# A change to a kernel

A Trainium2 kernel in raw Bass. Each change is traced through the code before it is run; then its result is given, and at the end why.

## The inputs

The reference program's inputs, by name, type and shape:

~~~text
x: float32 [16, 128, 256]
ctx_2048: float32 [16, 128, 256]
mask_BxSx4224_bf0: bool [16, 128, 528]
L0_xattn_wq: float32 [256, 256]
L0_xattn_wk: float32 [256, 256]
L0_xattn_wv: float32 [256, 256]
L0_xattn_wo: float32 [256, 256]
L0_ffn_wa: float32 [256, 16]
L0_ffn_rg: float32 [16, 256, 128]
L0_ffn_rgb: float32 [16, 128]
L0_ffn_rw1: float32 [16, 256, 128]
L0_ffn_rb1: float32 [16, 128]
L0_ffn_rw2: float32 [16, 128, 256]
L0_ffn_rb2: float32 [16, 256]
L0_ffn_sg: float32 [2, 256, 128]
L0_ffn_sgb: float32 [2, 128]
L0_ffn_sw1: float32 [2, 256, 128]
L0_ffn_sb1: float32 [2, 128]
L0_ffn_sw2: float32 [2, 128, 256]
L0_ffn_sb2: float32 [2, 256]
L1_xattn_Wq: float32 [128, 128]
L1_xattn_bq: float32 [128]
L1_xattn_Wk: float32 [32, 128]
L1_xattn_bk: float32 [32]
L1_xattn_Wv: float32 [32, 128]
L1_xattn_bv: float32 [32]
L1_xattn_Wo: float32 [128, 128]
L1_xattn_bo: float32 [128]
L1_ffn_W_up: float32 [1024, 256]
L1_ffn_W_gate: float32 [1024, 256]
L1_ffn_W_down: float32 [256, 1024]
~~~

## The kernel

This version passes the check below. Parts that the changes do not touch are left out, as marked.

~~~python
from contextlib import ExitStack
import numpy as np
import concourse.bass as bass
from concourse import mybir
ALU = mybir.AluOpType
ACT = mybir.ActivationFunctionType
AX = mybir.AxisListType
F32 = mybir.dt.float32
BF16 = mybir.dt.bfloat16
F16 = mybir.dt.float16
U32 = mybir.dt.uint32
I32 = mybir.dt.int32
P = 128
B = 16
D = 256
DB = D // P
GB = 4
NG = B // GB
TOK = GB * P
E = 16
ES = 18
F = 128
DE = 1024
EB = DE // P
H = 16
KV = 4
HD = P // H
T = D
TERMS = 3
ROWS = 48
X_SCALE = 1024.0
SPLIT_TOP = 8192.0
TINY = 1e-12
LN_EPS = 1e-5
QUANT_EPS = 1e-8
THIRDS = 3
ET = ES // THIRDS
CHUNKS = 3 * THIRDS
EW = 6 * D
BLOCKS = 2 * B + E
PAIRS = BLOCKS // 2
SLOTS = BLOCKS * P
SHARED_FIRST = B
UNITS = [("shared", n // 2, n % 2) for n in range(SHARED_FIRST)]
UNITS += [("routed", n, 0) for n in range(PAIRS)]
LAST_ROUTED = SHARED_FIRST + PAIRS - 1
LOADS = [u for u in UNITS if u[0] == "routed" or u[2] == 0]
XT_SLOTS = 6
WS_SLOTS = 4
YO_SLOTS = 3
def load_of(i):
    kind, n, _ = UNITS[i]
    return LOADS.index((kind, n, 0))
SHARED_UNIT = {(n, e): i for i, (kind, n, e) in enumerate(UNITS) if kind == "shared"}
LAST_USER = {load_of(i): i for i in range(len(UNITS))}
ABS_AT = {3: 0, 24: 1, 36: 2}
QUANT_AT = {7: 0, 26: 1, 39: 2}
PAIRS_C = GB // 2
SPG = PAIRS_C * KV
DVE_SPLITS = (0, 1, 3)
# ... lines 61 to 67 stand in the diff
        room = 0 if pauses(s) else STEPS if s > STEPS else min(2, max(0, s - 2 - t))
        at.append(list(range(t, min(t + room, STEPS))))
        t += len(at[-1])
    return at
def front():
    p = [("rows0", 0), ("xt", 0), ("q", 0), ("rows0", 1), ("mags", 0), ("k", 0), ("mags", 1), ("mags", 2), ("s", 0), ("mags", 3)]
    mags = {(0, "v"): (4,), (0, "pt"): (5, 6), (0, "q"): (7, 8)}
    high = {(0, "kv1"): (0,), (1, "pt"): (1,), (1, "k"): (2,), (1, "gates"): (3,), (2, "pt"): (4,), (2, "k"): (5,), (2, "gates"): (6,),
            (3, "pt"): (7,), (3, "route"): (8,)}
    for g in range(NG):
        later = [("xt", g + 1)] if g + 1 < NG else []
        later += [("v", g), ("pt", g)]
        later += [("q", g + 1)] if g + 1 < NG else []
        later += [("rank", g - 2)] if g >= 2 else []
        later += [("xt2", g - 1)] if g else []
        later += [("at", g)]
        later += [("k", g + 1)] if g + 1 < NG else []
        later += [("scales",)] if g == 0 else []
        later += [("route", g - 1)] if g else []
        later += [("o", g)]
        later += [("rows0", g + 2)] if g + 2 < NG else []
        later += [("s", g + 1)] if g + 1 < NG else []
        later += [("rows1", g), ("kv1", g)]
        later += [("gates", g - 1)] if g else []
        for piece in later:
            p += [piece] + [("mags", n) for n in mags.get((g, piece[0]), ())] + [("high", n) for n in high.get((g, piece[0]), ())]
    return p
def experts():
    among = {0: [("route", 3), ("gates", 3)], 2: [("rank", 3), ("turned",), ("total",)], 3: [("starts",)],
             4: [("blocks",)]}
    for g in range(NG):
        among[7 + g] = [("bias2", g)]
    for i, n in ABS_AT.items():
        among.setdefault(i, []).append(("abs", n))
    for i, n in QUANT_AT.items():
        among.setdefault(i, []).append(("quant", n))
    among[0] += [("keys", 0)]
    among[3] += [("allsum", 0)]
    among[8] += [("raw", 1)]
    among[25] = [("allsum", 1)]
    among[27] = [("raw", 2)]
    among[37] = [("allsum", 2)]
    p = [("hidden", 0), ("split", 0), ("hidden", 1), ("split", 1), ("rank", 2), ("xt2", 3)]
    for i in range(len(UNITS)):
        p += [("down", i)]
        if i + 2 < len(UNITS):
            p += [("hidden", i + 2)]
        p += [("evict", i)]
        if i + 2 < len(UNITS):
            p += [("split", i + 2)]
        p += among.get(i, [])
    p += [("gather", 0), ("combine", 0), ("combine", 1), ("rows2", 0), ("gather", 1), ("q1", 0), ("q1", 1), ("q1r", 0), ("q1r", 1),
          ("combine", 2), ("combine", 3), ("rows2", 1), ("q1", 2), ("q1", 3), ("q1r", 2), ("q1r", 3), ("gather", 2), ("gather", 3)]
    return p
def around(s):
    g, o = divmod(s, SPG)
    side = [[], [], [], []]
    if g + 1 < NG:
        t = GB * (g + 1)
        if o == 1:
            for n in range(GB):
                side[n] += [("combine", t + n)]
            side[2] += [("rows2", t // 2)]
        if o == 2:
            side[0] += [("rows2", t // 2 + 1)]
        if o == 3:
            side[0] += [("keys", g + 1)]
            side[1] += [("q1", t)]
            side[2] += [("q1r", t)]
            side[3] += [("q1", t + 1)]
        if o == 4:
            side[0] += [("q1r", t + 1)]
            side[1] += [("q1", t + 2)]
            side[2] += [("q1r", t + 2)]
            side[3] += [("q1", t + 3)]
        if o == 5:
            side[0] += [("q1r", t + 3)]
            side[3] += [("gather", 2 * g + 4), ("gather", 2 * g + 5)] if g + 2 < NG else []
    if g:
        n = 2 * (g - 1)
        if o == 0:
            side[3] += [("inv", n)]
        if o == 1:
            side[3] += [("nd", n)]
        if o == 2 and g < NG:
            side[1] += [("o1", n)]
            side[2] += [("o1s", n)]
        if o == 4:
            side[1] += [("inv", n + 1)]
        if o == 5:
            side[1] += [("nd", n + 1)]
        if o == 6:
            side[1] += [("o1", n + 1)]
            side[2] += [("o1s", n + 1)]
            side[3] += [("rows4", g - 1)]
    if pauses(s):
        if o:
            e = EB * (g - 1)
            side[0] += [("xt4", g - 1)]
            side[1] += [("ffn", e)]
            side[2] += [("ffn", e + 1), ("prod", e), ("ffn", e + 2)]
            side[3] += [("prod", e + 1), ("ffn", e + 3), ("prod", e + 2)]
        else:
            e = EB * (g - 2)
            side[0] += [("ffn", e + 4), ("prod", e + 3), ("ffn", e + 5)]
            side[1] += [("prod", e + 4), ("ffn", e + 6), ("prod", e + 5)]
            side[2] += [("ffn", e + 7), ("prod", e + 6), ("prod", e + 7)]
            side[3] += [("down4", 2 * g - 4), ("down4", 2 * g - 3), ("down4s", g - 2)]
    return side
def attention():
    p, flushed, last = [], set(), -1
    for s, steps in enumerate(scores()):
        going, side = s < STEPS, around(s)
        tiles = [(t, k) for t in steps for k in range(4)]
        each = len(tiles) // 4
        for n in range(4):
            if n == 1 and s % 2 == 0 and 0 < s <= STEPS:
                p += [("mt", s // 2 - 1)]
            if going:
                p += [("max", KV * s + n)]
            for t, k in tiles[each * n:each * n + each]:
                behind = t > 0 and t - 1 not in flushed
                if behind and k % 2 == 0:
                    p += [("pv", 2 * (t - 1) + k // 2)]
                p += [("st", 4 * t + k)]
                if behind and k == 2:
                    p += [("take", t - 1)]
                last = t
            if pauses(s) and n < 2 and last not in flushed:
                p += [("pv", 2 * last + n)]
                if n:
                    p += [("take", last)]
                    flushed.add(last)
            p += side[n]
# ... lines 202 to 210 stand in the diff
    for n in range(e + EB + 1, e + 2 * EB):
        p += [("ffn", n), ("prod", n - 1)]
    p += [("prod", e + 2 * EB - 1), ("down4", 2 * g), ("down4", 2 * g + 1), ("down4s", g)]
    return p
PIECES = front() + experts() + attention()
BANKS = 8
RINGS = {"main": (0, 1, 2, 3, 4, 5, 6), "max": (0, 1, 2), "st": (3, 4, 5, 6), "pv": (7,)}
def tiles_of(piece):
    what, *n = piece
    n = n[0] if n else 0
    two = [2 * n, 2 * n + 1]
    if what in ("xt", "q", "k", "v", "pt", "at", "xt2"):
        return [(what, m, "main", 1, 1) for m in two]
    if what in ("s", "o"):
        return [(what, m, "main", 1, 2) for m in two]
    if what in ("route", "rank", "turned", "total"):
        return [(what, n, "main", 1, 1)]
    if what == "starts":
        return [(what, n, "main", 1, 2)]
    if what == "blocks":
        return [(what, n, "main", 1, 2)]
    if what == "kv1":
        return [("k1", n, "main", 1, 2), ("v1", n, "main", 1, 1)]
    if what == "hidden":
        parts = 2 if UNITS[n][0] == "routed" else 1
        return [("gate", n, "main", 1, parts), ("up", n, "main", 1, parts)]
    if what == "down":
        return [("down" if UNITS[n][0] == "shared" else "downr", n, "main", 1, 1)]
    if what == "bias2":
        return [("ct", n, "main", 1, 1)] + [("bias2", m, "main", 1, 1) for m in two]
    if what == "q1":
        return [("q1", n, "max", 1, 2)]
    if what == "mt":
        return [("mt", n, "max", 1, 2)]
    if what == "max":
        return [("smax", m, "max", 1, 1) for m in two]
    if what == "st":
        return [("st", n, "st", 2, 1)]
    if what == "pv":
        return [("pv", n // 2, "pv", 1, 1)] if n % 2 == 0 else []
    if what == "o1":
        return [("o1", n, "max", 1, 1)]
    if what == "xt4":
        return [("xt4", m, "st", 1, 1) for m in two]
    if what == "ffn":
        return [("up4", n, "st", 1, 1), ("gate4", n, "st", 1, 1)]
    if what == "down4":
        return [("down4", n, "st", 1, 2)]
    return []
class Ring:
    def __init__(self):
        self.bank, self.full, self.empty, self.parts, self.after, self.counter = {}, {}, {}, {}, {}, {}
        owner, at, filled, emptied = {}, dict.fromkeys(RINGS, 0), {}, {}
        for piece in PIECES:
            for stage, n, ring, size, parts in tiles_of(piece):
                banks = [RINGS[ring][(at[ring] + b) % len(RINGS[ring])] for b in range(size)]
                at[ring] += size
                counter = self.counter[stage] = "tiles" if ring == "main" else stage
                filled[counter] = filled.get(counter, 0) + 1
                emptied[stage] = emptied.get(stage, 0) + parts
                self.bank[stage, n], self.parts[stage, n] = banks[0], parts
                self.full[stage, n], self.empty[stage, n] = filled[counter], emptied[stage]
# ... lines 273 to 280 left out
def rope_tables():
    inv = (np.float32(1.0) / np.float32(10000.0) ** (np.arange(0, HD, 2, dtype=np.float32) / np.float32(HD)))
    freq = np.arange(T, dtype=np.float32)[:, None] * inv.astype(np.float32)[None, :]
# ... lines 284 to 288 left out
    return np.ascontiguousarray(np.stack(q + k, axis=1))
def build(nc, a):
    with ExitStack() as ctx:
# ... lines 292 to 336 left out
        cum = sb("cum", [P, NG + 1, E], BF16)
# ... lines 338 to 348 left out
        mhi, mlo = sb("mhi", [32, 4, P], BF16), sb("mlo", [32, 4, P], BF16)
# ... lines 350 to 354 left out
        RW = sb("RW", [P, ES * EW // 2])
# ... lines 356 to 382 left out
        inv = sb("inv", [P, PAIRS_C, 64])
        num, den = (part(RS, 2048 + 1024 * k, 1024).rearrange("p (b k) -> p b k", b=GB) for k in range(2))
        U = [part(r, at, 2048).rearrange("p (h i k) -> p h i k", i=2, h=KV) for r, at in ((RS, 4096), (wqkvo, 0))]
        hlo = part(RS, 6144, 2048, F16).rearrange("p (e k) -> p e k", e=EB)
# ... lines 387 to 392 left out
        QS = [part(r, at, 4096, BF16).rearrange("p (b h k) -> p b h k", b=PAIRS_C, h=H) for r, at in ((xrow, 0), (RW, 4096))]
# ... lines 394 to 396 left out
        hhi = part(RW, 10240, 2048, F16).rearrange("p (e k) -> p e k", e=EB)
# ... lines 398 to 402 left out
        kd = nc.dram_tensor("k_scratch", [NG, TERMS, GB, HD, KV, T], BF16, kind="Internal").ap()
# ... lines 404 to 406 left out
        emptied = {st: sem(f"emptied_{st}") for st in RING.stages}
        x_in, ctx_in, ctxT_in = sems("x_in", NG), sems("ctx_in", 2), sems("ctxT_in", 2)
# ... lines 409 to 420 left out
        k_stored, xd_stored = sems("k_stored", NG), sems("xd_stored", NG)
# ... lines 422 to 432 left out
        m_stacked = sems("m_stacked", 4)
# ... lines 434 to 444 left out
        def empty(stage, n, done=None):
            return emptied[stage], RING.empty[stage, n] - (0 if done is None else RING.parts[stage, n] - done)
        def norm(n, g, count=1):
            return (n // 2 * NG + g) * count
# ... lines 449 to 451 left out
        def split_queries(eng, n):
            g, j = divmod(n, GB)
# ... lines 454 to 469 left out
        def _(sp):
# ... lines 471 to 479 left out
            def load_chunk(c):
                third, m = divmod(c, 3)
# ... lines 482 to 526 left out
            def at(g):
                if g + 2 < NG:
# ... lines 529 to 542 left out
            def kv1(g):
                if g == NG - 1:
# ... lines 545 to 547 left out
                if g + 2 < NG:
# ... lines 549 to 560 left out
            def evict(i):
# ... lines 562 to 566 left out
            def keys(g):
                sp.wait_ge(k_stored[g], 16)
                if g >= 2:
                    sp.wait_ge(*full("st", 4 * (SPG * (g - 1) - 1) + 3))
# ... lines 571 to 574 left out
                for i in range(2):
                    for r, term in enumerate((0, 0, 0, 1, 1, 2)):
                        sp.dma_start(KS[g % 2][64 * i + 8 * r:64 * i + 8 * r + 8, :, :, :].rearrange("d b h k -> d b (h k)"),
                                     kd[g, term].rearrange("(b i) d h k -> i d b (h k)", i=2)[i]).then_inc(k_stacked, 16)
            def q1(n):
                g, j = divmod(n, GB)
                i, p = j % 2, j // 2
                sp.wait_ge(q_split[i], n // 2 + 1)
                if g >= 2:
                    sp.wait_ge(*full("st", 4 * (SPG * (g - 1) - 1) + 3))
                if g:
                    sp.wait_ge(*full("smax", 64 * (g - 1) + 32 * p))
                if n == 0:
                    for k in range(NG):
                        sp.wait_ge(xd_stored[k], 16)
                if g == 0:
                    for r, term in enumerate((0, 1, 2, 0, 1, 0)):
                        at = 64 * i + HD * r
                        sp.dma_start(QS[0][at:at + HD, p, :, :].rearrange("r h k -> r (h k)"), qsplit[:, j, term, :])\
# ... lines 594 to 599 left out
            def stacked_queries(n):
                g, j = divmod(n, GB)
# ... lines 602 to 604 left out
                for r0, count in ((0, 3), (3, 2), (5, 1)):
                    at = 64 * i + HD * r0
                    sp.dma_start(QS[g % 2][at:at + HD * count, p, :, :].rearrange("r h k -> r (h k)"), flat[0:HD * count])\
                        .then_inc(q_stacked[j], 16)
            def take(t):
                if t % KV != KV - 1:
                    return
                g, p = divmod(t // KV, PAIRS_C)
                sp.wait_ge(*empty("pv", t))
                for q in range(KV):
                    sp.dma_start(inv[32 * q:32 * q + 32, p, :], U[p][32 * q + HD:32 * q + HD + 1, :, :, :].rearrange("r h i k -> r (h i k)"))\
                        .then_inc(sums_in[p], 16)
                if g:
                    sp.wait_ge(*full("o1", 2 * (g - 1) + p))
# ... lines 619 to 621 left out
            def inverses(n):
                g, p = divmod(n, PAIRS_C)
                sp.wait_ge(den_inv, n + 1)
                sp.dma_start(ud[n].rearrange("q h i (c k) -> (q h i c) k", k=64), inv[:, p, :]).then_inc(inv_stored, 16)
# ... lines 626 to 634 left out
            does = dict(at=at, kv1=kv1, down=down, evict=evict, keys=keys, q1r=q1, take=take, inv=inverses, down4s=down4)
# ... lines 636 to 638 left out
            sp.wait_ge(stored, 16 * NG)
        @block.gpsimd
        def _(pool):
# ... lines 642 to 688 left out
                pool.wait_ge(k_step, 3 * g + 3)
                pool.tensor_tensor(terms[:, 2, :], kres, terms[:, 1, :], ALU.subtract).then_inc(k_split, 1)
            def scales():
                pool.wait_ge(mags_done, 12)
                pool.partition_all_reduce(mags_all[:], mags6[:], P, bass.bass_isa.ReduceOp.max).then_inc(mags_full, 1)
            def high(n):
                c = CHUNK_ORDER[n]
                third, m = divmod(c, 3)
                for h in range(2):
                    experts = slice(third * ET + 3 * h, third * ET + 3 * h + 3)
                    pool.wait_ge(w_high, 2 * n + h + 1)
                    pool.tensor_tensor(W_parts[:, experts, m, 1, :], scaled[:, h, :, :], W_parts[:, experts, m, 0, :], ALU.subtract)\
                        .then_inc(w_low, 1)
            def keys(g):
                if g:
                    return
                pool.wait_ge(w_low, 2 * CHUNKS)
                pool.memset(KS[0], 1.0).then_inc(pads, 1)
                pool.wait_ge(k_split, NG)
                pool.memset(KS[1], 1.0).then_inc(pads, 1)
                load_raw(0)
            def load_raw(n):
                if n:
                    pool.wait_ge(tern_done, n)
                else:
                    pool.wait_ge(*full("o", B // 2 - 1))
                pool.dma_start(raw, a[("wup", "wgate", "wdown")[n]]).then_inc(raw_in, 16)
            def blocks():
                pool.wait_ge(placed, 1)
                pool.wait_ge(row_lo, NG)
                pool.wait_ge(xs_zeroed, 16)
                for n in range(2 * B):
                    pool.indirect_dma_start(xs, bass.IndirectOffsetOnAxis(pos[:, n:n + 1], 0), rows[:, n // 2, :], None)\
                        .then_inc(scattered, 16)
            def quant(n):
                pool.wait_ge(abs_sums, n + 1)
                pool.partition_all_reduce(wsum[:, n, 1:2], wsum[:, n, 0:1], P, bass.bass_isa.ReduceOp.add).then_inc(abs_total, 1)
            def gather(n):
                if n >= 2:
                    pool.wait_ge(combined, 2 * (2 * n - 2))
                else:
                    for k in range(YO_SLOTS):
                        pool.wait_ge(y_stored[k], 16 * ((PAIRS - 1 - k) // YO_SLOTS + 1))
                for t in (2 * n, 2 * n + 1):
                    for k in range(2):
                        pool.indirect_dma_start(yk[:, t % GB, k, :], None, ys, bass.IndirectOffsetOnAxis(pos[:, 2 * t + k:2 * t + k + 1], 0))\
                            .then_inc(y_back[n % 2], 16)
            def rows2(n):
                pair = slice(2 * n, 2 * n + 2)
                pool.wait_ge(ln_mv[0], NG + n + 1)
                pool.tensor_scalar(var[0][:, pair], mv[0][:, pair, 1], LN_EPS, None, ALU.add).then_inc(ln_var[0], 1)
                pool.wait_ge(ln_var[0], NG + n + 1)
                pool.tensor_tensor(rstd[0][:, pair], var[0][:, pair], minus_half[:, 0:2], ALU.pow).then_inc(ln_rstd[0], 1)
                if n >= 2:
                    pool.wait_ge(ln_rstd[0], NG + n + 1)
                    normalise_pair(pool, n)
            def nd(n):
                g, p = divmod(n, 2)
                pool.wait_ge(nd_in[p], 32 * KV * (g + 1))
                for j in (2 * p, 2 * p + 1):
                    pool.tensor_tensor(num[:, j, :], num[:, j, :], den[:, j, :], ALU.mult).then_inc(normed, 1)
            def q1(n):
# ... lines 751 to 756 stand in the diff
                e = n % EB
                pool.wait_ge(h_hi, n + 1)
                if e == 0 and n:
# ... lines 760 to 766 stand in the diff
                if (what, *n) == ("rows0", 0):
                    masks()
        @block.scalar
        def _(act):
            def xt(g):
                for d in range(DB):
                    act.wait_ge(*full("xt", 2 * g + d))
                    act.activation(xnT[g % 2][:, d, :], tile("xt", 2 * g + d), ACT.Copy).then_inc(emptied["xt"], 1)
            def q(g):
                for e in range(DB):
                    act.wait_ge(*full("q", 2 * g + e))
                    act.activation(qT[g % 2][:, e, :], tile("q", 2 * g + e), ACT.Copy, scale=1.0 / 16.0).then_inc(emptied["q"], 1)
            def s(g):
                for j in range(GB):
                    n = GB * g + j
                    act.wait_ge(neg_max, n // 2 + 1)
                    act.activation(pr[g % 2][:, j, :], tile("s", n // 2)[:, (j % 2) * D:(j % 2 + 1) * D], ACT.Exp,
                                   bias=nmax[:, n:n + 1], accum_out=rsum[:, n:n + 1]).then_inc(emptied["s"], 1)
            def at(g):
                for n in range(2):
                    act.wait_ge(*full("at", 2 * g + n))
                    if g >= 2 and n == 0:
                        act.wait_ge(row_lo, g - 1)
                        act.wait_ge(base_sum, g - 1)
                    act.activation(atT[g % 2][:, 2 * n:2 * n + 2, :, :].rearrange("p a b c -> p (a b c)"), tile("at", 2 * g + n),
                                   ACT.Copy).then_inc(emptied["at"], 1)
            def rows1(g):
                act.wait_ge(ln_done[1], GB * (g + 1))
                act.activation(rows[:, GB * g:GB * g + GB, 0:D], xn1[g % 2], ACT.Copy, scale=X_SCALE).then_inc(row_hi, 1)
            def xt2(g):
                for d in range(DB):
                    act.wait_ge(*full("xt2", 2 * g + d))
                    act.activation(xnT2[:, d, :], tile("xt2", 2 * g + d), ACT.Copy).then_inc(emptied["xt2"], 1)
            def route(g):
                act.wait_ge(*full("route", g))
                if g:
                    act.wait_ge(gate_step, GATE_STEPS * (g - 1) + 1)
                act.activation(el[:], tile("route", g)[:, 0:GB * E].rearrange("p (b e) -> p b e", b=GB), ACT.Exp, scale=-1.0)\
                    .then_inc(emptied["route"], 1)
            def high(n):
                c = CHUNK_ORDER[n]
                third, m = divmod(c, 3)
                act.wait_ge(scale_step, SCALE_STEPS)
                for h in range(2):
                    experts = slice(third * ET + 3 * h, third * ET + 3 * h + 3)
                    if n:
                        act.wait_ge(w_low, 2 * n + h - 1)
                    act.activation(scaled[:, h, :, :], W_raw[:, experts, m, :], ACT.Copy, scale=sc[:, 4, m:m + 1]).then_inc(w_scaled, 1)
                    act.wait_ge(w_scaled, 2 * n + h + 1)
                    act.activation(W_parts[:, experts, m, 0, :], scaled[:, h, :, :], ACT.Copy).then_inc(w_high, 1)
            def hidden(i):
                kind, n, e = UNITS[i]
                act.wait_ge(*full("gate", i))
                if i >= 2:
                    act.wait_ge(*empty("up", i - 2))
                else:
                    act.wait_ge(scale_step, SCALE_STEPS)
                for b in range(RING.parts["gate", i]):
                    at = slice(0, 2 * P) if kind == "shared" else slice(b * P, (b + 1) * P)
                    if kind == "routed" and n == 0:
                        act.wait_ge(*empty("blocks", 0))
                    bias = gb[:, E + e:E + e + 1] if kind == "shared" else bias_of[:, 2 * n + b:2 * n + b + 1]
                    act.activation(g_sb[:, i % 2, at], tile("gate", i)[:, at], ACT.Gelu, bias=bias, scale=fac[:, 2:3])\
                        .then_inc(emptied["gate"], 1)
            def split(i):
                act.wait_ge(*empty("up", i))
                if i >= 2:
                    act.wait_ge(*full("down" if UNITS[i - 2][0] == "shared" else "downr", i - 2))
                act.activation(yhi[:, i % 2, :], y_sb[:, i % 2, :], ACT.Copy, scale=fac[:, 4:5]).then_inc(y_hi, 1)
            def evict(i):
                kind, n, _ = UNITS[i]
                if kind == "routed":
                    act.wait_ge(*full("downr", i))
                    if n >= YO_SLOTS:
                        act.wait_ge(y_stored[n % YO_SLOTS], 16 * (n // YO_SLOTS))
                    act.activation(yo[:, n % YO_SLOTS, :, :].rearrange("p b k -> p (b k)"), tile("downr", i), ACT.Copy,
                                   scale=fac[:, 6:7]).then_inc(emptied["downr"], 1)
            def bias2(g):
                act.wait_ge(*full("ct", g))
                if g:
                    act.wait_ge(*full("bias2", 2 * g - 1))
                act.activation(combT, tile("ct", g)[0:ES, :], ACT.Copy).then_inc(emptied["ct"], 1)
            def magnitudes(n):
                act.wait_ge(raw_in, 16 * (n + 1))
                act.activation(tern[n][:], raw, ACT.Abs, accum_out=wsum[:, n, 0:1]).then_inc(abs_sums, 1)
            def st(n):
                act.wait_ge(*full("st", n))
                t, k = divmod(n, 4)
                if t:
                    act.wait_ge(weighted, 2 * (t - 1) + k // 2 + 1)
                act.activation(PT[:, k, :, :].rearrange("p i k -> p (i k)"), tile("st", n, 2), ACT.Exp, scale=float(HD) ** -0.5)\
                    .then_inc(emptied["st"], 1)
            def take(t):
                act.wait_ge(weighted, 2 * t + 2)
                g, p = divmod(t // KV, PAIRS_C)
                if t % KV == 0:
                    if g:
                        act.wait_ge(nd_in[p], 32 * KV * g)
                        act.wait_ge(sums_in[p], 16 * KV * g)
                    elif p:
# ... lines 867 to 880 stand in the diff
                    act.activation(xhi[:, d, :], tile("xt4", 2 * g + d), ACT.Copy).then_inc(x_hi, 1)
            def ffn(n):
                e = n % EB
                act.wait_ge(*full("up4", n))
                if n == 0:
                    act.wait_ge(ffn_consts, 7)
                if n >= 2:
                    act.wait_ge(*empty("gate4", n - 2))
                act.activation(s_sb[:, e % 2, :], tile("up4", n), ACT.Silu, scale=ffn_c[:, 0:1]).then_inc(emptied["up4"], 1)
                if e:
                    hidden_hi(n - 1)
                if e == EB - 1:
                    hidden_hi(n)
            def hidden_hi(n):
                e = n % EB
                act.wait_ge(*empty("gate4", n))
                if e == 0 and n:
# ... lines 898 to 904 stand in the diff
        @block.tensor
        def _(pe):
            def done(i, stage):
                i.then_inc(filled[RING.counter[stage]], 1)
            def mm(out, lhsT, rhs, first=True, last=True):
                return pe.matmul(out, lhsT, rhs, start=first, stop=last)
            def room(stage, n):
                for before in RING.after[stage, n]:
                    pe.wait_ge(*empty(*before))
            def transposes(stage, g, ln, x):
                for d in range(DB):
                    room(stage, 2 * g + d)
                    for j in range(GB):
                        if d == 0:
                            pe.wait_ge(ln_done[ln % 2], norm(ln, g, GB) + j + 1)
                        i = pe.transpose(tile(stage, 2 * g + d)[:, j * P:(j + 1) * P], x[:, j, d * P:(d + 1) * P], ident[:])
                    done(i, stage)
            def xt(g):
                if g == 0:
                    pe.wait_ge(consts, 1)
                transposes("xt", g, 0, xn0[g % 2])
            def project(stage, g, w):
                for e in range(DB):
                    room(stage, 2 * g + e)
                    for d in range(DB):
                        i = mm(tile(stage, 2 * g + e), w[:, d, e * P:(e + 1) * P], xnT[g % 2][:, d, :], d == 0, d == DB - 1)
                    done(i, stage)
            def q(g):
                if g == 0:
                    pe.wait_ge(w_attn0, 32)
                pe.wait_ge(*empty("xt", 2 * g + 1))
                project("q", g, wq0)
            def k(g):
                project("k", g, wk0)
            def s(g):
                pe.wait_ge(*empty("q", 2 * g + 1))
                pe.wait_ge(*empty("k", 2 * g + 1))
                pe.wait_ge(ctxT_in[g % 2], 16 * DB * (g // 2 + 1))
                for n in range(2):
                    room("s", 2 * g + n)
                    for j in (2 * n, 2 * n + 1):
                        for e in range(DB):
                            i = mm(tile("s", 2 * g + n)[:, (j % 2) * D:(j % 2 + 1) * D], qT[g % 2][:, e, j * P:(j + 1) * P],
                                   kcat[g % 2][:, e, j, :, :].rearrange("p a b -> p (a b)"), e == 0, e == DB - 1)
                    done(i, "s")
            def v(g):
                if g == 0:
                    pe.wait_ge(w_attn0v, 32)
                for n in range(2):
                    room("v", 2 * g + n)
                    for j in (2 * n, 2 * n + 1):
                        for d in range(DB):
                            i = mm(tile("v", 2 * g + n)[:, (j % 2) * D:(j % 2 + 1) * D], xnT[g % 2][:, d, j * P:(j + 1) * P],
                                   wv0[:, d, :], d == 0, d == DB - 1)
                    done(i, "v")
            def pt(g):
                for n in range(2):
                    room("pt", 2 * g + n)
                    for j in (2 * n, 2 * n + 1):
                        pe.wait_ge(*empty("s", 2 * g + n, j % 2 + 1))
                        for kb in range(2):
                            i = pe.transpose(tile("pt", 2 * g + n)[:, (j % 2) * D + kb * P:(j % 2) * D + (kb + 1) * P],
                                             pr[g % 2][:, j, kb * P:(kb + 1) * P], ident[:])
                    done(i, "pt")
            def at(g):
                pe.wait_ge(ctx_in[g % 2], 16 * (g // 2 + 1))
                pe.wait_ge(*empty("v", 2 * g + 1))
                for n in range(2):
                    room("at", 2 * g + n)
                    pe.wait_ge(*empty("pt", 2 * g + n))
                    for j in (2 * n, 2 * n + 1):
                        for d in range(DB):
                            for kb, w in enumerate((ctx_sb[g % 2], v_sb[g % 2])):
# ... lines 978 to 989 left out
            def kv1(g):
# ... lines 991 to 993 left out
                for r, w in enumerate((wk1, wk1r)):
# ... lines 995 to 1027 left out
            def turned():
                room("turned", 0)
                pe.wait_ge(scale_step, SCALE_STEPS)
                for n, x in enumerate((gb, ubs)):
                    i = pe.transpose(tile("turned", 0)[0:ES, n * P:(n + 1) * P], x[:], ident[:])
                done(i, "turned")
            def totals():
                room("total", 0)
                done(mm(tile("total", 0)[0:E, 0:1], cum[:, NG, :], ones[:, 0:1]), "total")
# ... lines 1037 to 1049 left out
            def hidden(i):
# ... lines 1051 to 1058 left out
                for m, stage in enumerate(("gate", "up")):
                    room(stage, i)
                    for b, w in enumerate(weights(i)):
                        out = tile(stage, i)[:, b * size:(b + 1) * size]
                        for k, (low, rest) in enumerate(((0, 0), (1, 0), (0, 1))):
                            for d in range(DB):
                                at = (2 * m + low) * D + d * F
                                last = mm(out, w[:, at:at + F], XT[slot][:, 2 * rest + d, b * size:(b + 1) * size],
# ... lines 1067 to 1073 left out
            def down(i):
# ... lines 1075 to 1077 left out
                for b in range(2):
                    w = weights(i)[b % len(weights(i))]
                    for k, (y, low) in enumerate(((yhi, 0), (yhi, 1), (ylo, 0))):
# ... lines 1081 to 1083 left out
            def bias2(g):
# ... lines 1085 to 1091 left out
                for n in range(2):
                    room("bias2", 2 * g + n)
                    if n == 0:
                        pe.wait_ge(*empty("ct", g))
                    for j in range(2):
                        i = mm(tile("bias2", 2 * g + n)[:, j * D:(j + 1) * D], combT[:, (2 * n + j) * P:(2 * n + j + 1) * P], b2[:])
                    done(i, "bias2")
            def q1(n):
                g, j = divmod(n, GB)
                room("q1", n)
# ... lines 1102 to 1104 left out
                for r, w in enumerate((wq1, wq1r)):
                    i = mm(tile("q1", n)[:, r * T:(r + 1) * T], w[:], xn3[:, j, :])
                done(i, "q1")
            def maxima(n):
                t, hh = divmod(n, KV)
                g, r = divmod(t, SPG)
                p, kv = divmod(r, KV)
# ... lines 1112 to 1118 left out
                for qb in range(2):
                    for i in range(2):
                        rows48 = slice(64 * i, 64 * i + ROWS)
                        last = mm(tile("smax", 2 * n + i)[:, qb * T:(qb + 1) * T],
                                  QS[g % 2][rows48, p, KV * kv + hh, qb * P:(qb + 1) * P], KS[g % 2][rows48, p, kv, :])
                        if qb:
                            done(last, "smax")
            def mt(n):
                room("mt", n)
                pe.wait_ge(*empty("smax", 16 * n + 15))
                done(pe.transpose(tile("mt", n)[0:32, 0:P], M[:, n % 4, :], ident[:]), "mt")
            def st(n):
                t, k = divmod(n, 4)
                g, r = divmod(t, SPG)
                p, kv = divmod(r, KV)
                kb, hf = divmod(k, 2)
                if k == 0 and kv % 2 == 0:
                    pe.wait_ge(m_stacked[2 * p + kv // 2], 64 * (g + 1))
                room("st", n)
                for i in range(2):
                    rows50 = slice(64 * i, 64 * i + ROWS + 2)
                    last = mm(tile("st", n, 2)[:, i * 512:(i + 1) * 512], KS[g % 2][rows50, p, kv, kb * P:(kb + 1) * P],
                              QS[g % 2][rows50, p, KV * kv + 2 * hf:KV * kv + 2 * hf + 2, :].rearrange("r h k -> r (h k)"))
                done(last, "st")
            def pv(n):
                t, kb = divmod(n, 2)
                g, r = divmod(t, SPG)
                p, kv = divmod(r, KV)
                if kb == 0:
                    room("pv", t)
                if t == 0 and kb == 0:
                    pe.wait_ge(*empty("v1", NG - 1))
                pe.wait_ge(*empty("st", 4 * t + 2 * kb + 1))
                for i in range(2):
                    at = ((2 * (GB * g + 2 * p + i) + kb) * KV + kv) * (HD + 1)
                    for hh in range(KV):
                        last = mm(tile("pv", t)[32 * hh:32 * hh + 32, i * T:(i + 1) * T], Vs[:, at:at + 32],
# ... lines 1156 to 1158 left out
            def o1(n):
                room("o1", n)
                for i in range(2):
                    pe.wait_ge(normed, 2 * n + i + 1)
                    last = mm(tile("o1", n)[:, i * T:(i + 1) * T], wo1[:], num[:, 2 * (n % 2) + i, :])
                done(last, "o1")
            def xt4(g):
                transposes("xt4", g, 3, xn4)
            def ffn(n):
                g, e = divmod(n, EB)
                for k, stage in enumerate(("up4", "gate4")):
                    room(stage, n)
                    if e == 0 and k == 0:
                        pe.wait_ge(*empty("xt4", 2 * g + 1))
                        if n == 0:
                            pe.wait_ge(ffn_consts, 7)
                    for m, x in enumerate((xhi, xlo)):
# ... lines 1176 to 1179 left out
            def down4(m):
                g, n = divmod(m, 2)
                room("down4", m)
                for j in (2 * n, 2 * n + 1):
                    k = 0
                    for h, ready in ((hhi, h_hi), (hlo, h_lo)):
                        for e in range(EB):
                            if n == 0 and j == 0:
                                pe.wait_ge(ready, EB * g + e + 1)
                            i = mm(tile("down4", m)[:, (j % 2) * D:(j % 2 + 1) * D], h[:, e, j * P:(j + 1) * P],
                                   tern[2][:, e * D:(e + 1) * D], k == 0, k == 2 * EB - 1)
                            k += 1
                done(i, "down4")
            does = dict(xt=xt, q=q, k=k, s=s, v=v, pt=pt, at=at, o=o, kv1=kv1, xt2=xt2, route=route, rank=rank, turned=turned,
                        total=totals, starts=starts, blocks=blocks, hidden=hidden, down=down, bias2=bias2, q1=q1, max=maxima,
                        mt=mt, st=st, pv=pv, o1=o1, xt4=xt4, ffn=ffn, down4=down4)
# ... lines 1196 to 1199 left out
        def _(dve):
# ... lines 1201 to 1219 left out
            def rows0(g):
                if g == 0:
                    statistics0(0)
                if g + 1 < NG:
# ... lines 1224 to 1265 left out
            def mags_of(c, first):
                third, m = divmod(c, 3)
                if first:
                    dve.wait_ge(zeroed, 2)
                    dve.wait_ge(w_small, 16 * 11)
                    for n, bias in enumerate((gb, ub)):
# ... lines 1272 to 1276 left out
            def magnitudes(n):
# ... lines 1278 to 1367 left out
            def turned():
                dve.wait_ge(*full("turned", 0))
                dve.wait_ge(base_sum, NG)
# ... lines 1371 to 1378 left out
            def starts():
                dve.wait_ge(*full("starts", 0))
                dve.wait_ge(emptied["rank"], NG)
# ... lines 1382 to 1413 left out
            def copy_weights(n):
                if n % 2 == 0:
                    if n == 0:
                        dve.wait_ge(*empty("blocks", 0, 1))
                        dve.wait_ge(w_low, 2 * CHUNKS)
                        dve.wait_ge(*full("route", NG - 1))
                    _, rows_of[n] = nc.values_load_multi_w_load_instructions(
                        row_of[0:1, 2 * n:2 * n + 4], engines=[mybir.EngineType.DVE], min_val=0, max_val=(E - 1) * EW,
                        skip_runtime_bounds_check_because="a row of owner has one 1 or none: the value is a multiple of EW up to E - 1")
# ... lines 1423 to 1433 left out
            def evict(i):
# ... lines 1435 to 1447 left out
            def bias2(g):
                for n in (2 * g, 2 * g + 1):
                    dve.wait_ge(*full("bias2", n))
# ... lines 1451 to 1453 left out
                    dve.tensor_tensor(at, at, tile("bias2", n), ALU.add).then_inc(emptied["bias2"], 1)
                    last_sum[n] = empty("bias2", n)
# ... lines 1456 to 1482 left out
            def combine(t):
                g, j = divmod(t, GB)
# ... lines 1485 to 1493 left out
                if t % 2:
                    for m in (t - 1, t):
                        dve.wait_ge(ln_stats[0], NG * GB + m + 1)
                        last = dve.bn_aggr(mv[0][:, m, :], stats[0][:, m, :])
                    last.then_inc(ln_mv[0], 1)
            def rows2(n):
                if n < 2:
                    dve.wait_ge(ln_rstd[0], NG + n + 1)
                    dve.wait_ge(ln_mv[0], NG + n + 1)
                    normalise_pair(dve, n)
            def q1(n):
                g, j = divmod(n, GB)
                dve.wait_ge(*full("q1", n))
                if n >= 2:
                    dve.wait_ge(q_step[n % 2], 4 * (n // 2) - 3)
                for r in range(2):
                    dve.scalar_tensor_tensor(out=qr[:, r, j % 2, :], in0=tile("q1", n)[:, r * T:(r + 1) * T], scalar=bq1[:, r:r + 1],
                                             in1=rope[:, r, :], op0=ALU.add, op1=ALU.mult).then_inc(emptied["q1"], 1)
                if n in DVE_SPLITS:
                    dve.wait_ge(*empty("q1", n))
                    split_queries(dve, n)
            def maxima(n):
                t, hh = divmod(n, KV)
                r = t % SPG
                p, kv = divmod(r, KV)
# ... lines 1519 to 1523 left out
            def mt(n):
                g, r = divmod(n, 4)
                dve.wait_ge(*full("mt", n))
                if g:
                    dve.wait_ge(m_stacked[r], 64 * g)
                t = tile("mt", n)[0:32, 0:P]
                dve.tensor_scalar(mhi[:, r, :], t, -1.0, None, ALU.mult).then_inc(emptied["mt"], 1)
                dve.wait_ge(*empty("mt", n, 1))
                dve.scalar_tensor_tensor(out=mlo[:, r, :], in0=t, scalar=-1.0, in1=mhi[:, r, :], op0=ALU.mult, op1=ALU.subtract)\
                    .then_inc(emptied["mt"], 1)
            def inverses(n):
                g, p = divmod(n, PAIRS_C)
                dve.wait_ge(sums_in[p], 16 * KV * (g + 1))
                dve.reciprocal(inv[:, p, :], inv[:, p, :]).then_inc(den_inv, 1)
            def o1(n):
                g, p = divmod(n, 2)
                t = GB * g + 2 * p
                dve.wait_ge(*full("o1", n))
                at = acc[:, t:t + 2, :].rearrange("p b k -> p (b k)")
                dve.scalar_tensor_tensor(out=at, in0=tile("o1", n), scalar=bo1[:, 0:1], in1=at, op0=ALU.add, op1=ALU.add)\
                    .then_inc(emptied["o1"], 1)
                dve.wait_ge(*empty("o1", n))
# ... lines 1546 to 1549 left out
            def rows4(g):
                normalise(3, g, xn4)
            def xt4(g):
                for d in range(DB):
                    dve.wait_ge(x_hi, 2 * g + d + 1)
                    dve.tensor_tensor(xlo[:, d, :], tile("xt4", 2 * g + d), xhi[:, d, :], ALU.subtract).then_inc(emptied["xt4"], 1)
            def ffn(n):
                e = n % EB
# ... lines 1558 to 1571 left out
            does = dict(rows0=rows0, k=k, s=s, v=v, pt=pt, o=o, rows1=rows1, mags=magnitudes, scales=scales, kv1=kv1, gates=gates,
                        rank=rank, turned=turned, total=totals, starts=starts, blocks=blocks, hidden=hidden, split=split, evict=evict,
                        bias2=bias2, quant=quant, combine=combine, rows2=rows2, q1r=q1, max=maxima, mt=mt, inv=inverses, o1s=o1, rows4=rows4,
                        xt4=xt4, prod=ffn, down4s=down4)
# ... lines 1576 to 1578 left out
def layouts(i):
# ... lines 1580 to 1586 left out
    pv = np.arange(P).reshape(KV, KV, HD).transpose(2, 1, 0).reshape(-1)
# ... lines 1588 to 1590 left out
    return {
# ... lines 1592 to 1600 left out
        "bq1": f(np.stack([bq[by_d], bq[turned]], axis=1)),
        "bk1": f(np.tile(np.stack([bk[k_by_d], bk[k_turned]], axis=1), (GB, 1))),
        "bv1": f(i["L1_xattn_bv"][None]), "wo1": f(Wo.T[pv]), "bo1": f(i["L1_xattn_bo"][:, None]),
        "wup": halves(i["L1_ffn_W_up"]), "wgate": halves(i["L1_ffn_W_gate"]),
        "wdown": f(i["L1_ffn_W_down"].T.reshape(EB, P, D).transpose(1, 0, 2).reshape(P, EB * D)),
# ... lines 1606 to 1617 left out
~~~

## The check

Each version is built for the chip and then run in the instruction-level simulator with its race detector on. The run must end, and the outputs must be finite and agree with the reference within bounds. A version can fail by a data race, a semaphore race, a deadlock, NaN or inf, wrong values, a read of memory that it has not written, or a refusal by the build. The simulator fills memory that was never written with NaN and refuses most reads of bytes that still belong to an earlier tile. The race detector takes semaphore waits and drains, with what follows from them, as order. Queue order serves between TensorE's matmuls and transposes, except in the row-tile case below; on another engine it does not order a compute instruction's write after an earlier compute instruction's read, whatever the distance. It also counts as data races, when nothing orders them, two engines on one PSUM bank and 32-partition quadrant, reads included; two matmuls from different row tiles of one tiling mode into one bank and quadrant; and two Pool instructions in which different Q7 cores both read or both write the same 16 partitions, the cores being counted from each operand's start partition. A wait on an engine's compute instruction covers its earlier compute instructions. Most reads of SBUF or PSUM bytes last written under another tensor's name are refused, padding included.

## Change 1, to the kernel above

~~~diff
--- before.py
+++ after.py
@@ -61,7 +61,7 @@
 STEPS = NG * SPG
 def pauses(s):
     g, o = divmod(s, SPG)
-    return o == SPG - 1 and 1 <= g <= NG - 2 or o == 0 and 2 <= g <= NG - 1
+    return o == SPG - 1 and 1 <= g <= NG - 1 or o == 0 and 2 <= g <= NG - 1
 def scores():
     at, t = [], 0
     for s in range(STEPS + 2):
@@ -202,9 +202,9 @@
             if n == 2 and s % 2 == 0 and 0 < s <= STEPS:
                 p += [("stack", s // 2 - 1)]
     g, e = NG - 1, EB * (NG - 2)
-    p += [("pv", 2 * STEPS - 2), ("pv", 2 * STEPS - 1), ("take", STEPS - 1), ("xt4", g - 1), ("ffn", e), ("ffn", e + 1), ("prod", e),
-          ("ffn", e + 2), ("prod", e + 1), ("o1", 2 * g), ("o1s", 2 * g), ("inv", 2 * g + 1)]
-    for n in range(e + 3, e + EB):
+    p += [("pv", 2 * STEPS - 2), ("pv", 2 * STEPS - 1), ("take", STEPS - 1), ("ffn", e + 4), ("prod", e + 3),
+          ("ffn", e + 5), ("prod", e + 4), ("o1", 2 * g), ("o1s", 2 * g), ("inv", 2 * g + 1)]
+    for n in range(e + 6, e + EB):
         p += [("ffn", n), ("prod", n - 1)]
     p += [("prod", e + EB - 1), ("nd", 2 * g + 1), ("down4", 2 * g - 2), ("o1", 2 * g + 1), ("down4", 2 * g - 1), ("o1s", 2 * g + 1),
           ("rows4", g), ("down4s", g - 1), ("xt4", g), ("ffn", e + EB)]
@@ -751,6 +751,14 @@
                 if n not in DVE_SPLITS:
                     pool.wait_ge(*empty("q1", n))
                     split_queries(pool, n)
+            def stack(n):
+                g, r = divmod(n, 4)
+                for i in range(2):
+                    for k, rest in enumerate((mhi, mlo)):
+                        pool.wait_ge(*empty("mt", n, k + 1))
+                        row = 64 * i + ROWS + k
+                        pool.dma_start(QS[g % 2][row:row + 1, r // 2, 8 * (r % 2):8 * (r % 2) + 8, :].rearrange("r h k -> r (h k)"),
+                                      rest[16 * i:16 * i + 16, r, :]).then_inc(m_stacked[r], 16)
             def rows4(g):
                 normalise(3, g)
             def ffn(n):
@@ -760,7 +768,7 @@
                     pool.wait_ge(*full("down4", 2 * (n // EB) - 1))
                 pool.tensor_tensor(hlo[:, e, :], h_sb[:, e % 2, :], hhi[:, e, :], ALU.subtract).then_inc(h_lo, 1)
             does = dict(rows0=rows0, rows1=rows1, kv1=kv1, scales=scales, high=high, keys=keys, blocks=blocks, raw=load_raw, allsum=quant, gather=gather,
-                        rows2=rows2, nd=nd, q1r=q1, rows4=rows4, ffn=ffn)
+                        rows2=rows2, nd=nd, q1r=q1, stack=stack, rows4=rows4, ffn=ffn)
             for what, *n in PIECES:
                 if what in does:
                     does[what](*n)
@@ -867,14 +875,6 @@
                         act.wait_ge(tern_done, 3)
                 act.activation(U[p][:, t % KV, :, :], tile("pv", t).rearrange("p (i k) -> p i k", i=2), ACT.Copy)\
                     .then_inc(emptied["pv"], 1)
-            def stack(n):
-                g, r = divmod(n, 4)
-                for i in range(2):
-                    for k, rest in enumerate((mhi, mlo)):
-                        act.wait_ge(*empty("mt", n, k + 1))
-                        row = 64 * i + ROWS + k
-                        act.dma_start(QS[g % 2][row:row + 1, r // 2, 8 * (r % 2):8 * (r % 2) + 8, :].rearrange("r h k -> r (h k)"),
-                                      rest[16 * i:16 * i + 16, r, :]).then_inc(m_stacked[r], 16)
             def xt4(g):
                 for d in range(DB):
                     act.wait_ge(*full("xt4", 2 * g + d))
@@ -898,7 +898,7 @@
                     act.wait_ge(*full("down4", 2 * (n // EB) - 1))
                 act.activation(hhi[:, e, :], h_sb[:, e % 2, :], ACT.Copy).then_inc(h_hi, 1)
             does = dict(xt=xt, q=q, s=s, at=at, rows1=rows1, xt2=xt2, route=route, high=high, hidden=hidden, split=split,
-                        evict=evict, bias2=bias2, abs=magnitudes, st=st, take=take, stack=stack, xt4=xt4, ffn=ffn)
+                        evict=evict, bias2=bias2, abs=magnitudes, st=st, take=take, xt4=xt4, ffn=ffn)
             for what, *n in PIECES:
                 if what in does:
                     does[what](*n)
~~~

### Trace

1. The diff, hunk by hunk.
 - `pauses`: the first clause now reaches `g <= NG - 1`, so with NG=4 and SPG=8 step s=31 (g=3, o=7) becomes a pause. This alters `scores()`, `around(31)` and the flush in `attention()`, and so the order in ring "st".
 - Tail of `attention()`: `xt4 2` and `ffn 16..19` leave the tail, which now begins with `pv 62`, `pv 63`, `take 31`, `ffn 20`, `prod 19`, `ffn 21`, `prod 20`, then loops n=22..23.
 - Pool gains `stack`: DMAs of `mhi`/`mlo` into rows 48, 49, 112 and 113 of `QS[g % 2]`, waiting on `emptied["mt"]` and incrementing `m_stacked[r]`.
 - Pool's `does` gains `stack`.
 - Scalar loses `stack`, and its `does` loses the entry.

2. Score schedule. STEPS=32 and s runs 0..33. In the steady state step s emits tile t=s-3, so s=14 gives t=11. The pauses at 15 and 16 give none; s=17 gives 12,13; s=18 gives 14,15; s=19 gives 16. The pauses at 23 and 24 recover likewise, with s=25 giving 20,21, s=26 giving 22,23, s=27 giving 24 and s=30 giving 27. Now s=31 gives none. At s=32 the room is min(2, 32-2-28)=2, giving 28,29. At s=33, `STEPS if s > STEPS` gives 30,31. Every t appears once.

3. Is any `pv` or `take` lost or doubled at the new pause? At s=31, last=27 and 27 is not flushed, so n=0 adds `pv 54`, and n=1 adds `pv 55` and `take 27`, then flushes 27. At s=32, t=28 finds `t - 1 not in flushed` false and adds nothing. t=29 then emits `pv 56`, `pv 57` and `take 28`. The tail emits 62, 63 and `take 31`. The sequence is complete.

4. Are the ffn pieces complete? For s=31, e=EB*2=16. side[0] has `xt4 2`; side[1] `ffn 16`; side[2] `ffn 17`, `prod 16`, `ffn 18`; side[3] `prod 17`, `ffn 19`, `prod 18`. The tail continues with 20..23 and `prod 19..23`, then `down4 4` and `down4 5`. Each number occurs once, and `xt4 2` precedes `ffn 16`. `rows4 2` (g-1=2) comes at s=30 in side[3] (o=6), before `xt4 2`.

5. Is the moved DMA legal? It runs SBUF to SBUF, BF16 to BF16, source `[16, 128]`, destination one row of 8x2x128 elements by the slice `8 * (r % 2)`. The instruction text is the same as Scalar's. The Trainium skill, in "DMA: Bandwidth & Descriptors", lets Pool issue plain copies through the software generator. `m_stacked[r]` gains 4 DMAs x 16 = 64 per group, agreeing with `pe.wait_ge(m_stacked[2 * p + kv // 2], 64 * (g + 1))` and with DVE's `64 * g`.

6. Does the move lose an order that Scalar's queue supplied? The sources are ordered by `pool.wait_ge(*empty("mt", n, k + 1))`. For the destination rows in groups 2 and 3, earlier readers are `st` matmuls two groups back. `mt n` is issued on TensorE after them, and DVE's `mt` waits `full("mt", n)` before incrementing `emptied["mt"]`. A wait covers earlier TensorE instructions, so those reads are behind the DMA on any issuing engine. Rewriting `mhi` is closed by `dve.wait_ge(m_stacked[r], 64 * g)`.

7. Pool's neighbours. Before the change Scalar issued `stack`; now it stands in Pool's program order behind Pool's own waits. Could a Pool wait ahead of a `stack` depend on that `stack`? Pool's `ffn(n)` has `pool.wait_ge(h_hi, n + 1)`. The increment to n+1 comes from Scalar's `hidden_hi(n)`, which is called from Scalar's `ffn(n + 1)` by `if e: hidden_hi(n - 1)`, except at e=7, where it runs at once. So Pool's `ffn(n)` needs Scalar to reach the next ffn piece.

8. Middle trip, s=15 and 16: `ffn 3` is in side[3] of s=15 and Scalar's `ffn 4` in side[0] of s=16. No score tiles lie between them, since both steps pause. `stack 7` is added at n=2 of s=16, after side[2] with `ffn 7`, whose `hidden_hi(7)` runs immediately. Pool passes `ffn 3..7`, then reaches `stack 7`; the scores that need it come at s=18 (t=14). No circle here, and s=23/24 has the same shape.

9. Last trip, s=31: the next step, 32, does not pause (g=4 > NG-1). `ffn 19` is in side[3] of s=31, so Pool stops at `h_hi >= 20`. Scalar's `ffn 19` (e=3) runs only `hidden_hi(18)`, making `h_hi` 19. `hidden_hi(19)` belongs to Scalar's `ffn 20`, which now lies in the tail, behind `st 112..127` and `take 28..31`.
 `stack 15` is emitted at s=32, n=2 (`s // 2 - 1` = 15, `0 < s <= STEPS` holds), after `ffn 19` in Pool's list.
 TensorE's `st 120`: t=30, r=6, p=1, kv=2, k=0, so `m_stacked[3]` must reach 64*4=256. `stack 3`, `stack 7` and `stack 11` give 192; the last 64 come only from `stack 15`.

10. The circle: Pool `ffn 19` waits for Scalar `ffn 20`; Scalar stands at `st 120`, waiting `full("st", 120)`; TensorE stands at `st 120`, waiting `m_stacked[3] >= 256`; that needs Pool's `stack 15`, queued behind `ffn 19`. No other printed code increments `m_stacked` or `h_hi`. All counts are fixed, so this holds on every schedule.

11. Does anything else break earlier? `nd 6` at s=33 also waits behind `ffn 19`, but its user `o1 6` follows `ffn 21` in the tail, so that delay alone is harmless. `inv 6` at s=32 needs the sums of `take 27`, which is already emitted. Ring lines 273 to 280 are left out, but they follow PIECES.

12. Weighing: each half of the change closes alone, but together they place `stack 15` behind a Pool wait that needs it. The steps before s=31 show no race. The forecast is a deadlock near the end of the attention phase, with TensorE, Scalar and Pool waiting in a ring.

Verdict before the run: it deadlocks (chance of passing: 3 in 100).

### Result

The version deadlocked.

~~~text
DeadlockException: Deadlock detected!
simulate(): machine quiescent with 6 timeline(s) still parked — deadlock:
  Core 0: PE waits for DVE, DVE waits for PE.
  Core 0: PE is stuck at I-6731 (EventSemaphore, just before kernel.py:910): emptied_gate4 (Sem142) is 19 and must be >= 20. DVE I-9502 (TensorScalarPtr, kernel.py:1563) would add 1, but comes 6 instructions after I-9492, where DVE is stuck; 12 more instructions would add to it.
  Core 0: DVE is stuck at I-9492 (EventSemaphore, just before kernel.py:1530): filled_mt (Sem102) is 15 and must be >= 16. PE I-6736 (Matmult, kernel.py:1129) would add 1, but comes 4 instructions after I-6731, where PE is stuck.
  Core 0: PL is stuck at I-1347 (TensorTensor, kernel.py:769): h_hi (Sem252) is 19 and must be >= 20. ACT I-2513 (Activation, kernel.py:899) would add 1, but comes 38 instructions after I-2455, where ACT is stuck; 12 more instructions would add to it.
  Core 0: SP is stuck at I-571 (DMACopy, kernel.py:625): den_inv (Sem248) is 6 and must be >= 7. DVE I-9497 (Reciprocal, kernel.py:1537) would add 1, but comes 3 instructions after I-9492, where DVE is stuck; 1 more instruction would add to it.
  Core 0: ACT is stuck at I-2455 (EventSemaphore, just before kernel.py:865): filled_st (Sem107) is 113 and must be >= 114. PE I-6733 (Matmult, kernel.py:910) would add 1, but comes 2 instructions after I-6731, where PE is stuck; 14 more instructions would add to it.
~~~

## Trying a fix

TensorE stands in `room` for `st 113`, whose two banks last held `up4 19` and `gate4 19`; hence `emptied_gate4` 19 of 20. Only `prod 19` adds the twentieth, but the change's tail puts it after `mt 15` on DVE. DVE waits there for `filled_mt` 16, which TensorE issues after `st 113`. Scalar's `filled_st` 114 and SP's `den_inv` 7 are downstream. Pool's `h_hi` 19 of 20 is the separate circle of steps 9 and 10, which would stop `st 120` next. The new pause at s=31 has no paused successor to drain it. A repair must finish product 19 and its high and low parts before scores resume. Draining inside s=31 keeps the pause and Pool's `stack`; delaying Pool's `ffn 19` alone would leave the bank held.

~~~diff
--- before.py
+++ after.py
@@ -168,4 +168,5 @@
             side[2] += [("ffn", e + 1), ("prod", e), ("ffn", e + 2)]
             side[3] += [("prod", e + 1), ("ffn", e + 3), ("prod", e + 2)]
+            side[3] += [("prod", e + 3)] if g == NG - 1 else []
         else:
             e = EB * (g - 2)
@@ -203,5 +204,5 @@
                 p += [("stack", s // 2 - 1)]
     g, e = NG - 1, EB * (NG - 2)
-    p += [("pv", 2 * STEPS - 2), ("pv", 2 * STEPS - 1), ("take", STEPS - 1), ("ffn", e + 4), ("prod", e + 3),
+    p += [("pv", 2 * STEPS - 2), ("pv", 2 * STEPS - 1), ("take", STEPS - 1), ("ffn", e + 4),
           ("ffn", e + 5), ("prod", e + 4), ("o1", 2 * g), ("o1s", 2 * g), ("inv", 2 * g + 1)]
     for n in range(e + 6, e + EB):
@@ -888,7 +889,8 @@
                     act.wait_ge(*empty("gate4", n - 2))
                 act.activation(s_sb[:, e % 2, :], tile("up4", n), ACT.Silu, scale=ffn_c[:, 0:1]).then_inc(emptied["up4"], 1)
-                if e:
+                drained = EB * (NG - 2) + 3
+                if e and n - 1 != drained:
                     hidden_hi(n - 1)
-                if e == EB - 1:
+                if e == EB - 1 or n == drained:
                     hidden_hi(n)
             def hidden_hi(n):
~~~

`prod 19` now frees `gate4 19` before DVE reaches `mt 15`, and Scalar's `ffn 19` issues both `hidden_hi(18)` and `hidden_hi(19)`, so Pool can pass `ffn 19` and reach `stack 15`. Each product and high part still occurs once, in order, and ring positions are unchanged. The product's left-out waits likely concern `ffn 17`, already supplied. The remaining risk is a race or another late circle that the deadlock hid. Chance of passing: 85 in 100.

The patched version passed the check.

The run confirms that the two circles together are gone and that no race hid behind them; neither the product's move nor the `hidden_hi` move was run alone, and the patched version was not run on a chip. It cures the fault, and both the pause and Pool's `stack` stay. Scalar now waits for `prod 19` before `st 112`. The try's sentence that a repair must finish product 19 and its high and low parts before scores resume is too strict: with `ffn 19` inside the pause, the bank has only to be emptied by a piece ahead of `mt 15` on Vector, and the high part, for which Pool waits, has only to be reachable before `st 120`. No score waits for the low part itself; it only stands ahead of `stack 15` in Pool's order. The forecast guessed at the product's left-out waits.

## Why change 1 failed

The deciding rule, from the code, is that each engine takes its pieces and their waits in program order, so a bank must be emptied by a piece that stands ahead of every wait on what TensorE issues after reusing it. At step 16 `ffn 4, prod 3` stood in side[0], before `mt 7`, with no `st` between; before the change the tail held `ffn 19` and `prod 19` alike, behind `mt 15`. A chip would hang too: the Trainium skill's page on debugging hangs names unsatisfiable semaphore waits as a cause.

The trace in hindsight. The outcome was reached mainly by a circle that is not the one the message reports. Step 9 decided it: Pool's `ffn 19`, Scalar's `ffn 20` and `stack 15` do form a circle; the message confirms Pool's stop, and the patched version removes it. That circle alone was not run.

Step 10 is false: "TensorE stands at `st 120`" and "Scalar stands at `st 120`". Both stop at `st 113`: TensorE on `emptied_gate4` 20, Scalar on `filled_st` 114.

Step 12 is false: "TensorE, Scalar and Pool waiting in a ring". The reported ring is TensorE and Vector; Scalar and Pool wait behind it. Its "each half of the change closes alone", read as each half being sound alone, is false as well: the reported ring needs only the new pause with its moved pieces, and no `stack` is in it.

Step 11 asked what breaks earlier, left the ring at the unseen lines and missed `prod 19` behind `mt 15`.

To carry over. When a pause moves a bank-filling piece ahead of other users of the same PSUM ring, check that the piece emptying that bank comes, on its own engine, before any wait on what the filling engine issues after reusing it.
